# A change to a kernel

A Trainium2 kernel in raw Bass. Each change is traced through the code before it is run; then its result is given, and at the end why.

## The kernel

This version passes the check below. Parts that the changes do not touch are left out, as marked.

~~~python
from contextlib import ExitStack
import concourse.bass as bass
from concourse import mybir
ALU = mybir.AluOpType
ACT = mybir.ActivationFunctionType
F32 = mybir.dt.float32
F32R = mybir.dt.float32r
BF16 = mybir.dt.bfloat16
U8 = mybir.dt.uint8
P = 128
HEAD = 64
PAIR = 2 * HEAD
# ... lines 13 to 15 left out
def graph_attention(nc, x, adj, w0, wo0, w1, wo1, gamma, beta, bias0, bias1, out):
    G, N, D = x.shape
    T = N // P
    K = D // P
    assert T == 2 and K == 2
    INNER0 = w0.shape[1] // 3
    INNER1 = w1.shape[1] // 3
# ... lines 23 to 26 left out
    STEPS = 3
    HEADS = 4
    FIRST_TURN, LAST_TURN = -1, G + 1
    def exists(g):
        return 0 <= g < G
# ... lines 32 to 36 left out
    def steps_before(S):
        n, u = divmod(S, STEPS)
        return 2 * clamp(n) + clamp(n - 1) + (u if exists(n) else 0)
# ... lines 40 to 44 left out
    BANKS = 3
    WARM = (32, 24, 12)
# ... lines 47 to 56 left out
    def filled(n, j):
        return bank_jobs_before(n, j) + 1
    def drained(n, j):
        return bank_jobs_before(n, j) + job_exists(n, j)
# ... lines 61 to 66 left out
    def wait_if(eng, semaphore, count):
        if count > 0:
            eng.wait_ge(semaphore, count)
    x_d = x.rearrange("g (t p) d -> g p t d", p=P)
    adj_d = adj.rearrange("g (t p) m -> g p t m", p=P)
    out_d = out.rearrange("g (t p) d -> g p t d", p=P)
    with ExitStack() as ctx:
# ... lines 74 to 77 left out
        def sem(name):
            return ctx.enter_context(nc.semaphore(name))
# ... lines 80 to 94 left out
        w0_v = slice(2 * INNER0, 3 * INNER0)
        w0_in = w0.rearrange("(k p) c -> p k c", p=P)
        def pair_columns(view, p):
# ... lines 98 to 104 stand in the diff
            (w1_raw, w1_hi, w1_lo),
            (wo1_raw, wo1_hi, wo1_lo),
        ]
        identity = sb("identity", [P, P])
        off_diagonal = sb("off_diagonal", [P, T, N], BF16)
# ... lines 110 to 114 left out
        x_in = sb("x_in", [P, T, D])
# ... lines 116 to 128 left out
        last_residual = sb("last_residual", [P, T, D])
        last_y = sb("last_y", [P, T, D])
# ... lines 131 to 134 left out
        h0T = sb("h0T", [P, K, N])
        h0T_hi = sb("h0T_hi", [P, K, N], F32R)
        h0T_lo = sb("h0T_lo", [P, K, N], F32R)
# ... lines 138 to 143 left out
        values0 = sb("values0", [P, T, INNER0])
        values1 = sb("values1", [P, T, INNER1])
        probs = sb("probs", [P, 2, HEADS, T, N])
        shift = sb("shift", [P, 2, HEADS, T])
        sums = sb("sums", [P, 2, HEADS, T])
        inverse = sb("inverse", [P, 2, HEADS, T])
        probsT = sb("probsT", [P, HEADS, T, N])
        attn0_hi = sb("attn0_hi", [P, PAIRS0, N], F32R)
        attn0_lo = sb("attn0_lo", [P, PAIRS0, N], F32R)
        attn1_hi = sb("attn1_hi", [P, PAIRS1, N], F32R)
        attn1_lo = sb("attn1_lo", [P, PAIRS1, N], F32R)
        head_bank = [bank(f"head{h}") for h in range(HEADS)]
        attended = bank("attended")
        jobs = [bank(f"jobs{b}") for b in range(BANKS)]
        w_loaded = [sem(f"w_loaded{c}") for c in range(len(parts))]
        gamma_beta_loaded = sem("gamma_beta_loaded")
        bias_loaded = sem("bias_loaded")
        x_loaded = sem("x_loaded")
        x_again_loaded = sem("x_again_loaded")
        adj0_loaded = sem("adj0_loaded")
        adj1_loaded = sem("adj1_loaded")
        y_stored = sem("y_stored")
# ... lines 166 to 173 stand in the diff
        relu_stats = sem("relu_stats")
        relu_moments = sem("relu_moments")
# ... lines 176 to 184 left out
        h1_written = sem("h1_written")
        residual0_written = sem("residual0_written")
# ... lines 187 to 192 stand in the diff
        job_drained = [sem(f"job_drained{b}") for b in range(BANKS)]
        scores_done = sem("scores_done")
        scores_taken = sem("scores_taken")
        exps_written = sem("exps_written")
        inverse_written = sem("inverse_written")
        probs_written = sem("probs_written")
        turned_done = sem("turned_done")
        probsT_written = sem("probsT_written")
        attended_done = sem("attended_done")
        attn_high = sem("attn_high")
        attn_low = sem("attn_low")
        last_out0_half_done = sem("last_out0_half_done")
# ... lines 205 to 210 stand in the diff
        block = ctx.enter_context(nc.Block())
        def attention_output(S, tile0, tile1):
            u = S % STEPS
            return tile0[:, 2 * u:2 * u + 2, :] if u < 2 else tile1[:, :, :]
        @block.sync
        def _(sp):
            def load_pair(p):
                raw, loaded = pair_columns(w0_raw, p), pair_columns(w0_in, p)
# ... lines 219 to 225 stand in the diff
                    for p in range(PAIRS0):
                        load_pair(p)
                    sp.dma_start(parts[W0_V][0], w0_in[:, :, w0_v]).then_inc(w_loaded[W0_V], 16)
                if exists(n + 1):
# ... lines 230 to 235 stand in the diff
                    sp.dma_start(bias0_rows[:, :, :], bias0.partition_broadcast(P)).then_inc(bias_loaded, 16)
                    sp.dma_start(bias1_rows[:, :, :], bias1.partition_broadcast(P)).then_inc(bias_loaded, 16)
                if exists(n):
                    wait_if(sp, residual0_written, clamp(n))
                    sp.dma_start(x_again[:, :, :], x_d[n]).then_inc(x_again_loaded, 16)
                if exists(n):
                    wait_if(sp, mask1_written, clamp(n))
                    sp.dma_start(adj1[:, :, :], adj_d[n]).then_inc(adj1_loaded, 16)
# ... lines 244 to 254 left out
        def _(pool):
# ... lines 256 to 262 left out
            pool.affine_select(out=off_diagonal[:, :, :], in_=off_diagonal[:, :, :],
                               compare_op=ALU.not_equal, fill=0.0, base=0, pattern=[[P, T], [-1, N]],
# ... lines 265 to 272 stand in the diff
                pool.wait_ge(inverse_written, HEADS * steps_before(S) + h + 1)
                head = probs[:, S % 2, h, :, :]
                pool.tensor_tensor(head, head, inverse[:, S % 2, h, :].unsqueeze(2).to_broadcast([P, T, N]),
                                   ALU.mult).then_inc(probs_written, 1)
# ... lines 277 to 285 left out
            def scale0(g):
                if not exists(g):
                    return
                pool.wait_ge(x_moments, g + 1)
                pool.tensor_tensor(eps_term[:, 0, :], moments[:, 0, :, 1], eps_tile[:, :], ALU.add)\
                    .then_inc(eps0_written, 1)
                pool.wait_ge(eps0_written, g + 1)
                pool.tensor_tensor(eps_term[:, 3, :], eps_term[:, 0, :], eps_tile[:, :], ALU.mult)\
                    .then_inc(eps_squared_written, 1)
                pool.wait_ge(eps_squared_written, g + 1)
                pool.wait_ge(relu_moments, g + 1)
                pool.tensor_tensor(eps_term[:, 1, :], eps_term[:, 3, :], moments[:, 1, :, 1],
                                   ALU.add).then_inc(var0_written, 1)
                pool.wait_ge(var0_written, g + 1)
                pool.tensor_tensor(ln_scale[:, 0, :], eps_term[:, 1, :], minus_half[:, :],
                                   ALU.pow).then_inc(scale0_written, 1)
            def add_bias0(n):
                if not exists(n):
                    return
                if n == 0:
                    pool.wait_ge(bias_loaded, 16 * 2)
                pool.wait_ge(x_again_loaded, 16 * (n + 1))
                wait_if(pool, job_drained[JOBS["out0", 0][0]], drained(n, ("out0", 0)) if n else 0)
                pool.tensor_tensor(residual0[:, :, :], x_again[:, :, :], bias0_rows[:, :, :],
                                   ALU.add).then_inc(residual0_written, 1)
            def add_bias1(n):
                if not exists(n - 1):
                    return
                pool.wait_ge(job_drained[JOBS["out0", 0][0]], drained(n, ("out0", 0)))
                if exists(n - 2):
# ... lines 316 to 322 stand in the diff
                scale1(n - 1)
                normalize(S, 2)
                normalize(S, 3)
                S = STEPS * n + 1
                add_bias0(n)
# ... lines 328 to 336 stand in the diff
                    break
                S = STEPS * n + 2
                normalize(S, 0)
                normalize(S, 1)
# ... lines 341 to 348 stand in the diff
            scale1(G - 1)
            pool.wait_ge(h1_written, G)
# ... lines 351 to 358 stand in the diff
        @block.scalar
        def _(act):
            act.dma_start(gamma_col[:, :], gamma).then_inc(gamma_beta_loaded, 16)
            act.dma_start(beta_col[:, :], beta).then_inc(gamma_beta_loaded, 16)
            def weights_high(part):
                raw, hi, _ = parts[part]
                act.wait_ge(w_loaded[part], 16 * K if part in W0_QK else 16)
                act.activation(hi, raw, ACT.Copy).then_inc(w_high, 1)
            def exps(S, h):
                if not step_exists(S):
                    return
                act.wait_ge(scores_taken, HEADS * steps_before(S) + h + 1)
                for t in range(T):
                    head = probs[:, S % 2, h, t, :]
                    last = act.activation(head, head, ACT.Exp, bias=shift[:, S % 2, h, t:t + 1], scale=-1.0,
                                          accum_out=sums[:, S % 2, h, t:t + 1])
                last.then_inc(exps_written, 1)
            def copy_turned(S, h):
                if not step_exists(S):
                    return
                act.wait_ge(turned_done, HEADS * steps_before(S) + h + 1)
                wait_if(act, attended_done, steps_before(S))
                act.activation(probsT[:, h, :, :], head_bank[h][:, :].rearrange("p (t n) -> p t n", t=T),
                               ACT.Copy).then_inc(probsT_written, 1)
            def attended_high(S):
                if not step_exists(S):
                    return
                act.wait_ge(attended_done, steps_before(S) + 1)
                act.activation(attention_output(S, attn0_hi, attn1_hi),
                               attended[:, :].rearrange("p (q n) -> p q n", q=2), ACT.Copy).then_inc(attn_high, 1)
            def job(n, j):
                name, p = j
# ... lines 391 to 396 stand in the diff
                    return
                act.wait_ge(job_done[b], filled(n, j))
                if name == "qk0":
                    act.activation(qk0_hi[:, p, :], jobs[b][:, :], ACT.Copy).then_inc(high_written, 1)
                elif name == "qk1":
                    act.activation(qk1_hi[:, p, :], jobs[b][:, :], ACT.Copy).then_inc(high_written, 1)
                elif name == "turn1":
                    act.activation(h1T_hi[:, :, :], jobs[b][:, :].rearrange("p (k n) -> p k n", k=K),
                                   ACT.Relu).then_inc(high_written, 1)
                elif name == "v0":
                    act.activation(values0[:, p, :], jobs[b][:, :], ACT.Copy).then_inc(job_drained[b], 1)
# ... lines 408 to 434 stand in the diff
                for h in range(HEADS):
                    copy_turned(S - 1, h)
                job(n, ("qk1", 0))
                if n < G - 1:
                    exps(S, 2)
                job(n, ("qk1", 1))
                if n == G - 1:
# ... lines 442 to 452 stand in the diff
                job(n, ("turn0", 0))
                job(n, ("v1", 0))
# ... lines 455 to 469 stand in the diff
                copy_turned(S - 1, h)
            attended_high(S - 1)
            for h in range(HEADS):
                exps(S, h)
            job(G - 1, ("v1", 0))
            job(G, ("turn1", 0))
            copy_turned(S, 0)
            copy_turned(S, 1)
            job(G, ("qk1", 0))
            job(G, ("qk1", 1))
            copy_turned(S, 2)
# ... lines 481 to 500 stand in the diff
                    return
                k = S % 2
                mask = mask0 if u < 2 else mask1
                if u == 0:
                    dve.wait_ge(mask0_written, n + 1)
                if u == 2:
                    dve.wait_ge(mask1_written, n)
                wait_if(dve, turned_done, HEADS * steps_before(S - 1))
                for h in heads:
                    dve.wait_ge(scores_done, 2 * steps_before(S) + h // 2 + 1)
                    for t in range(T):
                        last = dve.tensor_tensor_reduce(
                            out=probs[:, k, h, t, :], in0=head_bank[h][:, t * N:(t + 1) * N],
                            in1=mask[:, t, :], scale=-SCALE, scalar=HIGHEST, op0=ALU.add, op1=ALU.min,
                            accum_out=shift[:, k, h, t:t + 1])
                    last.then_inc(scores_taken, 1)
            def invert(S, h):
                if not step_exists(S):
                    return
                dve.wait_ge(exps_written, HEADS * steps_before(S) + h + 1)
                wait_if(dve, probs_written, HEADS * steps_before(S - 1))
                dve.reciprocal(inverse[:, S % 2, h, :], sums[:, S % 2, h, :]).then_inc(inverse_written, 1)
            def attended_low(S):
                if not step_exists(S):
                    return
                dve.wait_ge(attn_high, steps_before(S) + 1)
                dve.tensor_tensor(attention_output(S, attn0_lo, attn1_lo),
                                  attended[:, :].rearrange("p (q n) -> p q n", q=2),
                                  attention_output(S, attn0_hi, attn1_hi).bitcast(F32),
                                  ALU.subtract).then_inc(attn_low, 1)
            def find_moments(source, row, stats_done, moments_done, g):
                for t in range(T):
                    last = dve.bn_stats(stats[:, row, t, :], source[:, t, :])
                last.then_inc(stats_done, 1)
                dve.wait_ge(stats_done, g + 1)
# ... lines 536 to 547 stand in the diff
                                             ALU.subtract, ALU.max)
                last.then_inc(relu_written, 1)
            def norm0_relu(g):
                if not exists(g):
                    return
                dve.wait_ge(relu_written, g + 1)
                find_moments(relu_x, 1, relu_stats, relu_moments, g)
            def norm0_apply(g):
                if not exists(g):
                    return
                dve.wait_ge(scale0_written, g + 1)
                for t in range(T):
                    last = dve.tensor_scalar(h0[:, t, :], relu_x[:, t, :], moments[:, 1, t, 0:1],
                                             ln_scale[:, 0, t:t + 1], ALU.subtract, ALU.mult)
                last.then_inc(h0_written, 1)
# ... lines 563 to 575 left out
            def job(n, j):
# ... lines 577 to 588 left out
                elif name == "turn1":
                    dve.wait_ge(high_written, splits_before(n, j) + 1)
                    dve.scalar_tensor_tensor(out=h1T_lo[:, :, :].rearrange("p k n -> p (k n)"), in0=jobs[b][:, :],
                                             scalar=0.0,
                                             in1=h1T_hi[:, :, :].rearrange("p k n -> p (k n)").bitcast(F32),
                                             op0=ALU.max, op1=ALU.subtract).then_inc(job_drained[b], 1)
                elif name == "turn0":
                    if n == FIRST_TURN:
                        dve.wait_ge(gamma_beta_loaded, 16 * 2)
                    dve.wait_ge(job_done[b], filled(n, j))
# ... lines 599 to 604 stand in the diff
                    dve.wait_ge(residual0_written, n)
                    wait_if(dve, residual1_written, n - 1)
                    dve.tensor_tensor(x_mid[:, :, :], jobs[b][:, :].rearrange("p (t d) -> p t d", t=T),
                                      residual0[:, :, :], ALU.add).then_inc(job_drained[b], 1)
                elif name == "out1":
                    dve.wait_ge(job_done[b], filled(n, j))
                    dve.wait_ge(residual1_written, n - 1)
                    wait_if(dve, y_stored, 16 * clamp(n - 2))
                    dve.tensor_tensor(y[:, :, :], jobs[b][:, :].rearrange("p (t d) -> p t d", t=T),
                                      residual1[:, :, :], ALU.add).then_inc(job_drained[b], 1)
# ... lines 615 to 620 stand in the diff
            def make_mask0(g):
                if not exists(g):
                    return
                if g == 0:
                    dve.wait_ge(constants, 2)
                dve.wait_ge(adj0_loaded, 16 * (g + 1))
                dve.scalar_tensor_tensor(out=mask0[:, :, :], in0=adj0[:, :, :], scalar=-1.0, in1=off_diagonal[:, :, :],
                                         op0=ALU.add, op1=ALU.mult).then_inc(mask0_written, 1)
            def make_mask1(g):
                if not exists(g):
                    return
                if exists(g - 1):
                    dve.wait_ge(scores_taken, HEADS * (steps_before(STEPS * g + 2) + 1))
# ... lines 634 to 651 stand in the diff
                norm1_apply(n - 1)
                if n > 1:
                    job(n, ("qk0", 3))
# ... lines 655 to 691 stand in the diff
                make_mask0(n + 1)
                job(n, ("qk0", 0))
                invert(S, 2)
                invert(S, 3)
                job(n, ("qk0", 1))
# ... lines 697 to 716 left out
            for t in range(T):
                last = dve.bn_aggr(moments[:, 2, t, :], stats[:, 2, t, :])
            last.then_inc(mid_moments, 1)
# ... lines 720 to 723 left out
            job(G, ("turn1", 0))
            make_mask1(G - 1)
            job(G, ("qk1", 0))
            job(G, ("qk1", 1))
# ... lines 728 to 738 stand in the diff
            job(G, ("out1", 0))
# ... lines 740 to 746 stand in the diff
            def attend(S, last_graph=False):
                if not step_exists(S):
                    return
                n, u = divmod(S, STEPS)
                if u == 0:
                    pe.wait_ge(job_drained[JOBS["v0", 0][0]], drained(n, ("v0", 0)))
# ... lines 753 to 759 stand in the diff
                        for e in range(2):
                            if u < 2:
                                c = PAIR * (2 * u + q) + HEAD * e
                                v = values0[:, t, c:c + HEAD]
# ... lines 764 to 770 stand in the diff
                        last.then_inc(last_pair_done, 1)
                last.then_inc(attended_done, 1)
            def score(S):
# ... lines 774 to 776 left out
                for q in range(2):
                    if u < 2:
# ... lines 779 to 781 left out
                        hi, lo = qk0_hi[:, p, :], qk0_lo[:, p, :]
                    else:
                        pe.wait_ge(job_drained[JOBS["qk1", q][0]], drained(n, ("qk1", q)))
                        hi, lo = qk1_hi[:, q, :], qk1_lo[:, q, :]
                    wait_if(pe, probsT_written, HEADS * (steps_before(S - 1) - 1) + 2 * q + 2)
                    if not step_exists(S - 2):
                        wait_if(pe, scores_taken, HEADS * (steps_before(S) - 1) + 2 * q + 2)
                    for t in range(T):
                        for c, (a, k) in enumerate(((hi, hi), (hi, lo), (lo, hi))):
                            for e in range(2):
                                rows = slice(HEAD * e, HEAD * (e + 1))
                                last = pe.matmul(head_bank[2 * q + e][:, t * N:(t + 1) * N],
                                                 a[rows, t * P:(t + 1) * P], k[rows, N:2 * N],
                                                 start=(c == 0), stop=(c == 2))
                    last.then_inc(scores_done, 1)
            def turn_probs(S, in_front=False, heads=range(HEADS)):
# ... lines 798 to 804 stand in the diff
                        wait_if(pe, probsT_written, HEADS * (steps_before(S) - 1) + h + 1)
                    for t in range(T):
                        for c in range(T):
                            last = pe.transpose(head_bank[h][:, c * N + t * P:c * N + (t + 1) * P],
                                                probs[:, S % 2, h, t, c * P:(c + 1) * P], identity[:, :])
                    last.then_inc(turned_done, 1)
            def products(out_ap, left, right, chunks):
                (left_hi, left_lo), (right_hi, right_lo) = left, right
                for c in range(chunks):
                    for m, (a, b) in enumerate(((left_hi, right_hi), (left_hi, right_lo), (left_lo, right_hi))):
                        last = pe.matmul(out_ap, a(c), b(c), start=(c == 0 and m == 0),
                                         stop=(c == chunks - 1 and m == 2))
                return last
            def both(hi, lo, f):
                return (lambda c: f(hi, c)), (lambda c: f(lo, c))
            def job(n, j):
                name, p = j
                b = JOBS[j][0]
                if not job_exists(n, j):
# ... lines 824 to 838 stand in the diff
                elif name == "turn1":
# ... lines 840 to 850 stand in the diff
                    h = both(h0T_hi, h0T_lo, lambda a, c: a[:, c, :])
                    for half in range(2):
                        at = half * INNER0 + p * PAIR
                        last = products(jobs[b][:, half * N:(half + 1) * N],
                                        both(w0_hi, w0_lo, lambda a, c: a[:, c, at:at + PAIR]), h, K)
                elif name == "qk1":
                    h = both(h1T_hi, h1T_lo, lambda a, c: a[:, c, :])
                    for half in range(2):
                        at = half * INNER1 + p * PAIR
                        last = products(jobs[b][:, half * N:(half + 1) * N],
                                        both(w1_hi, w1_lo, lambda a, c: a[:, c, at:at + PAIR]), h, K)
                elif name == "v0":
                    last = products(jobs[b][:, 0:INNER0],
                                    both(h0T_hi, h0T_lo, lambda a, c: a[:, c, p * P:(p + 1) * P]),
                                    both(w0_hi, w0_lo, lambda a, c: a[:, c, 2 * INNER0:3 * INNER0]), K)
                elif name == "v1":
                    for t in range(T):
                        last = products(jobs[b][:, t * INNER1:(t + 1) * INNER1],
# ... lines 869 to 875 left out
                elif name == "out1":
                    for t in range(T):
                        last = products(jobs[b][:, t * D:(t + 1) * D],
                                        both(attn1_hi, attn1_lo, lambda a, c: a[:, c, t * P:(t + 1) * P]),
                                        both(wo1_hi, wo1_lo, lambda a, c: a[:, c, :]), PAIRS1)
                else:
                    h = h0 if name == "turn0" else h1
                    for t in range(T):
                        for k in range(K):
                            last = pe.transpose(jobs[b][:, k * N + t * P:k * N + (t + 1) * P],
                                                h[:, t, k * P:(k + 1) * P], identity[:, :])
                last.then_inc(job_done[b], 1)
            def warm(turns, to):
                for _ in range(turns):
                    pe.transpose(to[:, 0:P], identity[:, :], identity[:, :])
            def last_out0():
                pe.wait_ge(attn_low, steps_before(STEPS * (G - 1) + 1) + 1)
                pe.wait_ge(job_drained[2], bank_jobs_before(G, ("out0", 0)))
                for t in range(T):
                    last = products(jobs[2 - 2 * t][:, t * D:(t + 1) * D],
                                    both(attn0_hi, attn0_lo, lambda a, c: a[:, c, t * P:(t + 1) * P]),
                                    both(wo0_hi, wo0_lo, lambda a, c: a[:, c, :]), PAIRS0)
# ... lines 898 to 925 stand in the diff
                if n == G - 1:
                    break
                S = STEPS * n + 2
# ... lines 929 to 936 stand in the diff
                job(n, ("qk0", 0))
                job(n, ("qk0", 1))
            S = STEPS * G - 1
            attend(S - 2)
# ... lines 941 to 946 left out
            warm(WARM[2], attended)
            job(G, ("turn1", 0))
            turn_probs(S, heads=(0, 1))
            job(G, ("qk1", 0))
# ... lines 951 to 958 stand in the diff
            last_out1()
def kernel(x, adj, L0_gnn_gamma, L0_gnn_beta, L0_gnn_w_qkv, L0_gnn_w_out, L0_gnn_b_out,
# ... lines 961 to 965 left out
    D = x.shape[-1]
# ... lines 967 to 985 left out
~~~

## The check

Each version is built for the chip and then run in the instruction-level simulator with its race detector on. The run must end, and the outputs must be finite and agree with the reference within bounds. A version can fail by a data race, a semaphore race, a deadlock, NaN or inf, wrong values, a read of memory that it has not written, or a refusal by the build. The simulator fills memory that was never written with NaN and refuses most reads of bytes that still belong to an earlier tile. The race detector takes semaphore waits and drains, with what follows from them, as order. Queue order serves between TensorE's matmuls and transposes, except in the row-tile case below; on another engine it does not order a compute instruction's write after an earlier compute instruction's read, whatever the distance. It also counts as data races, when nothing orders them, two engines on one PSUM bank and 32-partition quadrant, reads included; two matmuls from different row tiles of one tiling mode into one bank and quadrant; and two Pool instructions in which different Q7 cores both read or both write the same 16 partitions, the cores being counted from each operand's start partition. A wait on an engine's compute instruction covers its earlier compute instructions. Most reads of SBUF or PSUM bytes last written under another tensor's name are refused, padding included.

## Change 1, to the kernel above

~~~diff
--- before.py
+++ after.py
@@ -98,7 +98,7 @@
             return view[:, :, 0:2 * INNER0].rearrange("p k (h c) -> p k h c", h=2)[:, :, :, p * PAIR:(p + 1) * PAIR]
         W0_QK = [0, 1, 2, 3]
         W0_V, WO0_ALL, W1_ALL, WO1_ALL = range(4, 8)
-        LATE = [W0_V, WO0_ALL, W1_ALL, WO1_ALL]
+        HIGH_ORDER = [0, 1, 2, 3, W0_V, WO0_ALL, W1_ALL, WO1_ALL]
         parts = [(pair_columns(w0_raw, p), pair_columns(w0_hi, p), pair_columns(w0_lo, p)) for p in range(PAIRS0)] + [
             (w0_raw[:, :, w0_v], w0_hi[:, :, w0_v], w0_lo[:, :, w0_v]),
             (wo0_raw, wo0_hi, wo0_lo),
@@ -166,8 +166,7 @@
         cleared = sem("cleared")
         constants = sem("constants")
         w_high = sem("w_high")
-        w_low = sem("w_low")
-        w_low_late = sem("w_low_late")
+        w_low = [sem(f"w_low{c}") for c in range(len(parts))]
         x_stats = sem("x_stats")
         x_moments = sem("x_moments")
         relu_written = sem("relu_written")
@@ -187,6 +186,8 @@
         residual1_written = sem("residual1_written")
         mask0_written = sem("mask0_written")
         mask1_written = sem("mask1_written")
+        first_h0T_written = sem("first_h0T_written")
+        first_h0T_high = sem("first_h0T_high")
         h0T_low = sem("h0T_low")
         high_written = sem("high_written")
         job_done = [sem(f"job_done{b}") for b in range(BANKS)]
@@ -205,6 +206,8 @@
         last_mid_half = sem("last_mid_half")
         last_pair_done = sem("last_pair_done")
         last_pair_high = sem("last_pair_high")
+        last_v1_written = sem("last_v1_written")
+        last_probs_written = sem("last_probs_written")
         last_residual_written = sem("last_residual_written")
         last_out1_done = sem("last_out1_done")
         last_y_written = sem("last_y_written")
@@ -219,7 +222,7 @@
                 for k in range(K):
                     sp.dma_start(raw[:, k], loaded[:, k]).then_inc(w_loaded[p], 16)
             def one_turn(n):
-                if exists(n + 1):
+                if exists(n + 1) and n != 0:
                     wait_if(sp, relu_written, clamp(n + 1))
                     sp.dma_start(x_in[:, :, :], x_d[n + 1]).then_inc(x_loaded, 16)
                 if n == FIRST_TURN:
@@ -230,6 +233,8 @@
                     wait_if(sp, mask0_written, clamp(n + 1))
                     sp.dma_start(adj0[:, :, :], adj_d[n + 1]).then_inc(adj0_loaded, 16)
                 if n == FIRST_TURN:
+                    sp.wait_ge(relu_written, 1)
+                    sp.dma_start(x_in[:, :, :], x_d[1]).then_inc(x_loaded, 16)
                     sp.dma_start(wo0_raw, wo0.rearrange("(k p) c -> p k c", p=P)).then_inc(w_loaded[WO0_ALL], 16)
                     sp.dma_start(w1_raw, w1.rearrange("(k p) c -> p k c", p=P)).then_inc(w_loaded[W1_ALL], 16)
                     sp.dma_start(wo1_raw, wo1.rearrange("(k p) c -> p k c", p=P)).then_inc(w_loaded[WO1_ALL], 16)
@@ -265,8 +270,8 @@
                                channel_multiplier=1).then_inc(constants, 1)
             def weights_low(part):
                 raw, hi, lo = parts[part]
-                pool.wait_ge(w_high, part + 1)
-                pool.tensor_tensor(lo, raw, hi.bitcast(F32), ALU.subtract).then_inc(w_low_late, 1)
+                pool.wait_ge(w_high, HIGH_ORDER.index(part) + 1)
+                pool.tensor_tensor(lo, raw, hi.bitcast(F32), ALU.subtract).then_inc(w_low[part], 1)
             def normalize(S, h):
                 if not step_exists(S):
                     return
@@ -316,7 +321,24 @@
                     pool.wait_ge(job_drained[JOBS["out1", 0][0]], drained(n, ("out1", 0)))
                 pool.tensor_tensor(residual1[:, :, :], x_mid[:, :, :], bias1_rows[:, :, :],
                                    ALU.add).then_inc(residual1_written, 1)
-            for n in range(FIRST_TURN, G):
+            scale0(0)
+            pool.wait_ge(w_low[0], 1)
+            weights_low(1)
+            pool.wait_ge(relu_written, 2)
+            weights_low(3)
+            weights_low(W0_V)
+            for h in range(HEADS):
+                normalize(0, h)
+            scale0(1)
+            normalize(1, 0)
+            normalize(1, 1)
+            add_bias0(0)
+            normalize(1, 2)
+            normalize(1, 3)
+            pool.wait_ge(h0T_low, 2)
+            weights_low(WO0_ALL)
+            weights_low(W1_ALL)
+            for n in range(1, G):
                 S = STEPS * n
                 normalize(S, 0)
                 normalize(S, 1)
@@ -328,9 +350,6 @@
                 normalize(S, 0)
                 normalize(S, 1)
                 scale0(n + 1)
-                if n == FIRST_TURN:
-                    weights_low(W0_V)
-                    weights_low(WO0_ALL)
                 normalize(S, 2)
                 normalize(S, 3)
                 if n == G - 1:
@@ -341,8 +360,7 @@
                 add_bias1(n)
                 normalize(S, 2)
                 normalize(S, 3)
-                if n == 0:
-                    weights_low(W1_ALL)
+                if n == 1:
                     weights_low(WO1_ALL)
             add_bias1(G - 1)
             normalize(STEPS * G - 1, 0)
@@ -351,8 +369,8 @@
             normalize(STEPS * G - 1, 1)
             normalize(STEPS * G - 1, 2)
             normalize(STEPS * G - 1, 3)
-            for h in range(HEADS):
-                normalize(STEPS * G + 2, h)
+            normalize(STEPS * G + 2, 0)
+            normalize(STEPS * G + 2, 1)
             pool.wait_ge(job_drained[JOBS["out0", 0][0]], drained(G, ("out0", 0)))
             pool.tensor_tensor(last_residual[:, :, :], x_mid[:, :, :], bias1_rows[:, :, :],
                                ALU.add).then_inc(last_residual_written, 1)
@@ -391,6 +409,17 @@
                 b = JOBS[j][0]
                 if not job_exists(n, j):
                     return
+                if name == "turn0" and n == FIRST_TURN:
+                    for k in range(K):
+                        if k < K - 1:
+                            act.wait_ge(first_h0T_written, k + 1)
+                        else:
+                            act.wait_ge(job_drained[b], drained(n, j))
+                        last = act.activation(h0T_hi[:, k, :], h0T[:, k, :], ACT.Copy)
+                        if k < K - 1:
+                            last.then_inc(first_h0T_high, 1)
+                    last.then_inc(high_written, 1)
+                    return
                 if name == "turn0":
                     act.wait_ge(job_drained[b], drained(n, j))
                     act.activation(h0T_hi[:, :, :], h0T[:, :, :], ACT.Copy).then_inc(high_written, 1)
@@ -408,27 +437,61 @@
                 else:
                     act.activation(values1[:, :, :], jobs[b][:, :].rearrange("p (t c) -> p t c", t=T),
                                    ACT.Copy).then_inc(job_drained[b], 1)
-            for n in range(FIRST_TURN, G):
+            weights_high(0)
+            weights_high(1)
+            weights_high(2)
+            job(FIRST_TURN, ("turn0", 0))
+            weights_high(3)
+            weights_high(W0_V)
+            job(FIRST_TURN, ("qk0", 0))
+            weights_high(WO0_ALL)
+            job(FIRST_TURN, ("qk0", 1))
+            weights_high(W1_ALL)
+            job(0, ("qk0", 2))
+            exps(0, 0)
+            exps(0, 1)
+            job(0, ("qk0", 3))
+            exps(0, 2)
+            exps(0, 3)
+            job(0, ("v0", 0))
+            exps(1, 0)
+            job(0, ("v0", 1))
+            for h in range(HEADS):
+                copy_turned(0, h)
+            exps(1, 1)
+            job(0, ("turn0", 0))
+            exps(1, 2)
+            attended_high(0)
+            exps(1, 3)
+            job(0, ("qk0", 0))
+            job(0, ("qk0", 1))
+            for h in range(HEADS):
+                copy_turned(1, h)
+            for n in range(1, G):
                 S = STEPS * n
                 attended_high(S - 2)
                 exps(S, 0)
-                job(n, ("qk0", 2))
+                if n > 1:
+                    job(n, ("qk0", 2))
                 exps(S, 1)
-                if n == 0:
-                    job(n, ("qk0", 3))
                 exps(S, 2)
+                if n == 1:
+                    job(n, ("qk0", 2))
                 exps(S, 3)
-                for h in range(HEADS):
-                    copy_turned(S - 1, h)
-                if n != 0:
-                    job(n, ("qk0", 3))
+                if n > 1:
+                    for h in range(HEADS):
+                        copy_turned(S - 1, h)
+                job(n, ("qk0", 3))
                 S = STEPS * n + 1
                 attended_high(S - 2)
-                job(n, ("turn1", 0))
+                if n > 1:
+                    job(n, ("turn1", 0))
                 exps(S, 0)
                 job(n, ("v0", 0))
                 exps(S, 1)
                 job(n, ("v0", 1))
+                if n == 1:
+                    job(n, ("turn1", 0))
                 if n == G - 1:
                     exps(S, 2)
                     exps(S, 3)
@@ -442,11 +505,8 @@
                     break
                 exps(S, 3)
                 S = STEPS * n + 2
-                if n == FIRST_TURN:
-                    for p in W0_QK:
-                        weights_high(p)
-                if n == 0:
-                    weights_high(W1_ALL)
+                if n == 1:
+                    weights_high(WO1_ALL)
                 attended_high(S - 2)
                 exps(S, 0)
                 exps(S, 1)
@@ -455,15 +515,9 @@
                 exps(S, 2)
                 for h in range(HEADS):
                     copy_turned(S - 1, h)
-                if n == FIRST_TURN:
-                    weights_high(W0_V)
                 job(n, ("qk0", 0))
                 exps(S, 3)
-                if n == FIRST_TURN:
-                    weights_high(WO0_ALL)
                 job(n, ("qk0", 1))
-                if n == 0:
-                    weights_high(WO1_ALL)
             S = STEPS * G - 1
             attended_high(S - 2)
             for h in range(HEADS):
@@ -481,20 +535,19 @@
             copy_turned(S, 3)
             for h in range(HEADS):
                 exps(S + 3, h)
-            attended_high(S)
-            job(G, ("v1", 0))
             for h in range(HEADS):
                 copy_turned(S + 3, h)
+            attended_high(S)
             act.wait_ge(last_pair_done, 1)
-            act.activation(attn0_hi[:, 0, :], attended[:, 0:N], ACT.Copy).then_inc(last_pair_high, 1)
+            act.activation(attn0_hi[:, 0, :], jobs[1][:, 0:N], ACT.Copy).then_inc(last_pair_high, 1)
             act.wait_ge(attended_done, steps_before(S + 3) + 1)
             act.activation(attn0_hi[:, 1, :], jobs[0][:, N:2 * N], ACT.Copy).then_inc(attn_high, 1)
         @block.vector
         def _(dve):
             def weights_low(part):
                 raw, hi, lo = parts[part]
-                dve.wait_ge(w_high, part + 1)
-                dve.tensor_tensor(lo, raw, hi.bitcast(F32), ALU.subtract).then_inc(w_low, 1)
+                dve.wait_ge(w_high, HIGH_ORDER.index(part) + 1)
+                dve.tensor_tensor(lo, raw, hi.bitcast(F32), ALU.subtract).then_inc(w_low[part], 1)
             def take_scores(S, heads):
                 n, u = divmod(S, STEPS)
                 if not step_exists(S):
@@ -536,12 +589,15 @@
                 for t in range(T):
                     last = dve.bn_aggr(moments[:, row, t, :], stats[:, row, t, :])
                 last.then_inc(moments_done, 1)
-            def norm0_x(g):
+            def norm0_x_moments(g):
                 if not exists(g):
                     return
                 wait_if(dve, scale0_written, g)
                 dve.wait_ge(x_loaded, 16 * (g + 1))
                 find_moments(x_in, 0, x_stats, x_moments, g)
+            def norm0_x(g):
+                if not exists(g):
+                    return
                 dve.wait_ge(x_moments, g + 1)
                 for t in range(T):
                     last = dve.tensor_scalar(relu_x[:, t, :], x_in[:, t, :], moments[:, 0, t, 0:1], 0.0,
@@ -599,6 +655,8 @@
                     for k in range(K):
                         last = dve.tensor_scalar(h0T[:, k, :], jobs[b][:, k * N:(k + 1) * N], gamma_col[:, k:k + 1],
                                                  beta_col[:, k:k + 1], ALU.mult, ALU.add)
+                        if n == FIRST_TURN and k < K - 1:
+                            last.then_inc(first_h0T_written, 1)
                     last.then_inc(job_drained[b], 1)
                 elif name == "out0":
                     dve.wait_ge(job_done[b], filled(n, j))
@@ -615,6 +673,16 @@
             def h0_low(n):
                 if not exists(n + 1):
                     return
+                if n == FIRST_TURN:
+                    for k in range(K):
+                        if k < K - 1:
+                            dve.wait_ge(first_h0T_high, k + 1)
+                        else:
+                            dve.wait_ge(high_written, 1)
+                        last = dve.tensor_tensor(h0T_lo[:, k, :], h0T[:, k, :], h0T_hi[:, k, :].bitcast(F32),
+                                                 ALU.subtract)
+                    last.then_inc(h0T_low, 1)
+                    return
                 dve.wait_ge(high_written, splits_before(n, ("turn0", 0)) + 1)
                 dve.tensor_tensor(h0T_lo[:, :, :], h0T[:, :, :], h0T_hi[:, :, :].bitcast(F32),
                                   ALU.subtract).then_inc(h0T_low, 1)
@@ -634,18 +702,55 @@
                 dve.wait_ge(adj1_loaded, 16 * (g + 1))
                 dve.tensor_scalar(mask1[:, :, :], adj1[:, :, :], -1.0, -MASKED, ALU.add, ALU.mult)\
                    .then_inc(mask1_written, 1)
-            for n in range(FIRST_TURN, G):
+            norm0_x_moments(0)
+            norm0_x(0)
+            norm0_relu(0)
+            norm0_apply(0)
+            weights_low(0)
+            job(FIRST_TURN, ("turn0", 0))
+            h0_low(FIRST_TURN)
+            weights_low(2)
+            make_mask0(0)
+            norm0_x_moments(1)
+            norm0_x(1)
+            job(FIRST_TURN, ("qk0", 0))
+            job(FIRST_TURN, ("qk0", 1))
+            take_scores(0, (0, 1, 2))
+            invert(0, 0)
+            take_scores(0, (3,))
+            job(0, ("qk0", 2))
+            invert(0, 1)
+            job(0, ("qk0", 3))
+            invert(0, 2)
+            norm0_relu(1)
+            invert(0, 3)
+            take_scores(1, (0, 1, 2, 3))
+            norm0_apply(1)
+            invert(1, 0)
+            job(0, ("turn0", 0))
+            h0_low(0)
+            invert(1, 1)
+            attended_low(0)
+            invert(1, 2)
+            invert(1, 3)
+            make_mask0(1)
+            job(0, ("qk0", 0))
+            job(0, ("qk0", 1))
+            for n in range(1, G):
                 S = STEPS * n
                 attended_low(S - 2)
                 take_scores(S, (0, 1, 2, 3))
                 invert(S, 0)
-                job(n, ("qk0", 2))
-                invert(S, 1)
-                if n == 0:
-                    job(n, ("qk0", 3))
+                if n == 1:
+                    invert(S, 1)
+                else:
+                    job(n, ("qk0", 2))
+                    invert(S, 1)
                 job(n, ("out0", 0))
                 norm1_moments(n)
                 invert(S, 2)
+                if n == 1:
+                    job(n, ("qk0", 2))
                 invert(S, 3)
                 if n == 1:
                     job(n, ("qk0", 3))
@@ -655,37 +760,30 @@
                 S = STEPS * n + 1
                 attended_low(S - 2)
                 take_scores(S, (0, 1))
-                job(n, ("turn1", 0))
+                if n > 1:
+                    job(n, ("turn1", 0))
                 take_scores(S, (2, 3))
                 invert(S, 0)
+                norm0_x_moments(n + 1)
                 norm0_x(n + 1)
                 invert(S, 1)
+                if n == 1:
+                    job(n, ("turn1", 0))
                 norm0_relu(n + 1)
                 make_mask1(n - 1)
                 job(n, ("qk1", 0))
-                if n == 0:
-                    norm0_apply(n + 1)
                 invert(S, 2)
                 job(n, ("qk1", 1))
                 if n == G - 1:
                     break
                 S = STEPS * n + 2
-                if n != 0:
-                    norm0_apply(n + 1)
-                if n == FIRST_TURN:
-                    weights_low(0)
+                norm0_apply(n + 1)
                 invert(S - 1, 3)
                 attended_low(S - 2)
-                if n == FIRST_TURN:
-                    weights_low(1)
                 take_scores(S, (0, 1))
                 job(n, ("turn0", 0))
                 take_scores(S, (2, 3))
-                if n == FIRST_TURN:
-                    weights_low(2)
                 h0_low(n)
-                if n == FIRST_TURN:
-                    weights_low(3)
                 invert(S, 0)
                 invert(S, 1)
                 job(n, ("out1", 0))
@@ -728,11 +826,20 @@
             take_scores(S + 3, (0, 1, 2))
             invert(S + 3, 0)
             take_scores(S + 3, (3,))
-            for h in range(1, HEADS):
+            invert(S + 3, 1)
+            dve.wait_ge(job_done[1], filled(G, ("v1", 0)))
+            dve.tensor_copy(values1[:, :, :], jobs[1][:, :].rearrange("p (t c) -> p t c", t=T))\
+               .then_inc(job_drained[1], 1)
+            for h in (2, 3):
                 invert(S + 3, h)
+                dve.wait_ge(inverse_written, HEADS * steps_before(S + 3) + h + 1)
+                for t in range(T):
+                    last = dve.tensor_scalar(probs[:, (S + 3) % 2, h, t, :], probs[:, (S + 3) % 2, h, t, :],
+                                             inverse[:, (S + 3) % 2, h, t:t + 1], None, ALU.mult)
+                last.then_inc(last_probs_written, 1)
             attended_low(S)
             dve.wait_ge(last_pair_high, 1)
-            dve.tensor_tensor(attn0_lo[:, 0, :], attended[:, 0:N], attn0_hi[:, 0, :].bitcast(F32), ALU.subtract)
+            dve.tensor_tensor(attn0_lo[:, 0, :], jobs[1][:, 0:N], attn0_hi[:, 0, :].bitcast(F32), ALU.subtract)
             dve.wait_ge(attn_high, steps_before(S + 3) + 1)
             dve.tensor_tensor(attn0_lo[:, 1, :], jobs[0][:, N:2 * N], attn0_hi[:, 1, :].bitcast(F32),
                               ALU.subtract).then_inc(attn_low, 1)
@@ -740,7 +847,7 @@
             dve.wait_ge(last_residual_written, 1)
             for t in range(T):
                 dve.wait_ge(last_out1_done, t + 1)
-                dve.tensor_tensor(last_y[:, t, :], jobs[1 - t][:, t * D:(t + 1) * D], last_residual[:, t, :],
+                dve.tensor_tensor(last_y[:, t, :], head_bank[t][:, t * D:(t + 1) * D], last_residual[:, t, :],
                                   ALU.add).then_inc(last_y_written, 1)
         @block.tensor
         def _(pe):
@@ -753,7 +860,8 @@
                     pe.wait_ge(job_drained[JOBS["v0", 1][0]], drained(n, ("v0", 1)))
                 if u == 2:
                     pe.wait_ge(job_drained[JOBS["v1", 0][0]], drained(n, ("v1", 0)))
-                wait_if(pe, attn_low, steps_before(S))
+                if not last_graph:
+                    wait_if(pe, attn_low, steps_before(S))
                 for q in range(2):
                     pe.wait_ge(probsT_written, HEADS * steps_before(S) + 2 * q + 2)
                     for t in range(T):
@@ -764,7 +872,7 @@
                             else:
                                 c = PAIR * q + HEAD * e
                                 v = values1[:, t, c:c + HEAD]
-                            to = jobs[0] if last_graph and q == 1 else attended
+                            to = jobs[1 - q] if last_graph else attended
                             last = pe.matmul(to[HEAD * e:HEAD * (e + 1), q * N:(q + 1) * N], v,
                                              probsT[:, 2 * q + e, t, :], start=(t == 0), stop=(t == T - 1))
                     if last_graph and q == 0:
@@ -798,7 +906,10 @@
                 if not step_exists(S):
                     return
                 for h in heads:
-                    pe.wait_ge(probs_written, HEADS * steps_before(S) + h + 1)
+                    if S == STEPS * G + 2 and h > 1:
+                        pe.wait_ge(last_probs_written, h - 1)
+                    else:
+                        pe.wait_ge(probs_written, HEADS * steps_before(S) + h + 1)
                     if step_exists(S + 1) and not in_front:
                         pe.wait_ge(scores_taken, HEADS * steps_before(S + 1) + h + 1)
                     else:
@@ -824,15 +935,15 @@
                     return
                 if name == "qk0":
                     if n <= 0:
-                        pe.wait_ge(w_low, p + 1)
+                        pe.wait_ge(w_low[p], 1)
                     pe.wait_ge(h0T_low, n + JOBS[j][1] + 1)
                 elif name == "v0":
                     if n == 0:
-                        pe.wait_ge(w_low_late, LATE.index(W0_V) + 1)
+                        pe.wait_ge(w_low[W0_V], 1)
                     pe.wait_ge(h0T_low, n + 1)
                 elif name in ("qk1", "v1"):
                     if n == 1:
-                        pe.wait_ge(w_low_late, LATE.index(W1_ALL) + 1)
+                        pe.wait_ge(w_low[W1_ALL], 1)
                     pe.wait_ge(job_drained[JOBS["turn1", 0][0]], drained(n, ("turn1", 0)))
                 elif name == "turn0":
                     pe.wait_ge(h0_written, n + 2)
@@ -840,11 +951,11 @@
                     pe.wait_ge(h1_written, n)
                 elif name == "out0":
                     if n == 1:
-                        pe.wait_ge(w_low_late, LATE.index(WO0_ALL) + 1)
+                        pe.wait_ge(w_low[WO0_ALL], 1)
                     pe.wait_ge(attn_low, steps_before(STEPS * (n - 1) + 1) + 1)
                 else:
                     if n == 2:
-                        pe.wait_ge(w_low_late, LATE.index(WO1_ALL) + 1)
+                        pe.wait_ge(w_low[WO1_ALL], 1)
                     pe.wait_ge(attn_low, steps_before(STEPS * (n - 1) + 2) + 1)
                 wait_if(pe, job_drained[b], bank_jobs_before(n, j))
                 if name == "qk0":
@@ -898,28 +1009,50 @@
                     last.then_inc(last_out0_half_done if t == 0 else job_done[2], 1)
             def last_out1():
                 pe.wait_ge(attn_low, steps_before(STEPS * G + 2) + 1)
-                pe.wait_ge(job_drained[1], drained(G, ("v1", 0)))
                 for t in range(T):
-                    last = products(jobs[1 - t][:, t * D:(t + 1) * D],
+                    last = products(head_bank[t][:, t * D:(t + 1) * D],
                                     both(attn0_hi, attn0_lo, lambda a, c: a[:, c, t * P:(t + 1) * P]),
                                     both(wo1_hi, wo1_lo, lambda a, c: a[:, c, :]), PAIRS1)
                     last.then_inc(last_out1_done, 1)
             pe.wait_ge(constants, 1)
             warm(WARM[0], jobs[BANKS - 1])
-            for n in range(FIRST_TURN, G):
+            job(FIRST_TURN, ("turn0", 0))
+            warm(WARM[1], jobs[BANKS - 1])
+            job(FIRST_TURN, ("qk0", 0))
+            job(FIRST_TURN, ("qk0", 1))
+            job(0, ("qk0", 2))
+            score(0)
+            job(0, ("qk0", 3))
+            job(0, ("v0", 0))
+            score(1)
+            job(0, ("v0", 1))
+            turn_probs(0)
+            job(0, ("turn0", 0))
+            attend(0)
+            job(0, ("qk0", 0))
+            job(0, ("qk0", 1))
+            turn_probs(1)
+            for n in range(1, G):
                 S = STEPS * n
                 attend(S - 2)
                 score(S)
-                job(n, ("qk0", 2))
-                job(n, ("out0", 0))
+                if n == 1:
+                    job(n, ("out0", 0))
+                    job(n, ("qk0", 2))
+                else:
+                    job(n, ("qk0", 2))
+                    job(n, ("out0", 0))
                 turn_probs(S - 1)
                 job(n, ("qk0", 3))
                 S = STEPS * n + 1
                 attend(S - 2)
                 score(S)
-                job(n, ("turn1", 0))
+                if n > 1:
+                    job(n, ("turn1", 0))
                 job(n, ("v0", 0))
                 job(n, ("v0", 1))
+                if n == 1:
+                    job(n, ("turn1", 0))
                 turn_probs(S - 1)
                 job(n, ("qk1", 0))
                 job(n, ("qk1", 1))
@@ -929,8 +1062,6 @@
                 attend(S - 2)
                 score(S)
                 job(n, ("turn0", 0))
-                if n == FIRST_TURN:
-                    warm(WARM[1], jobs[BANKS - 1])
                 job(n, ("v1", 0))
                 job(n, ("out1", 0))
                 turn_probs(S - 1)
@@ -951,8 +1082,8 @@
             job(G, ("qk1", 1))
             turn_probs(S, heads=(2, 3))
             score(S + 3)
+            job(G, ("v1", 0))
             attend(S)
-            job(G, ("v1", 0))
             turn_probs(S + 3)
             attend(S + 3, last_graph=True)
             job(G, ("out1", 0))
~~~

### Trace

1. The diff, hunk by hunk:
   - `LATE` becomes `HIGH_ORDER`; `w_low` becomes one semaphore per part.
   - New semaphores: `first_h0T_written`, `first_h0T_high`, `last_v1_written` (no printed use), `last_probs_written`.
   - SP: the load of `x_d[1]` into `x_in` moves to the first turn, behind `relu_written` 1.
   - Pool: turns -1 and 0 are unrolled; `normalize(S+3, 2..3)` is removed.
   - Act: turns -1 and 0 are unrolled; the first `turn0` is split by k; turn 1 is reordered; `job(G, v1)` is removed; the first half of the last attention is read from `jobs[1]`.
   - DVE: the same unrolling; `norm0_x` is split; it now copies `values1` at the end and normalizes heads 2 and 3.
   - PE: unrolled; turn 1 runs out0 before qk0 2 and v0 before turn1; at the end v1 goes in front of `attend(S)`; the last attention uses `jobs[1 - q]`, and the last out1 uses `head_bank[t]`.

2. Weight parts. Act calls `weights_high` on 0, 1, 2, 3, W0_V, WO0, W1 and, at n == 1, WO1. That is `HIGH_ORDER`, so `HIGH_ORDER.index(part) + 1` counts correctly. Low parts: DVE does 0 and 2; Pool does 1, 3, W0_V, WO0, W1, WO1. Each `w_low[c]` gets exactly one increment. WO1 sits behind `if n == G - 1: break`, so G must exceed 2; G is not printed.

3. Startup cycle? Act raises w_high to 3 and then waits for `first_h0T_written`. DVE reaches that after `weights_low(0)` (w_high 1) and PE's turn0 (h0_written 1). `h0_low(FIRST_TURN)` follows Act's two copies. Pool needs `w_low[0]`, then `relu_written` 2, which DVE raises in `norm0_x(1)`; that needs x_loaded 32, and SP issues the second load after relu_written 1. No cycle.

4. Does `norm0_x(1)` overwrite `relu_x` while `norm0_apply(0)` reads it? Both are DVE, where queue order is not enough. Between them DVE waits on `job_done` of turn0, which PE issued after `h0_written` 1. Closed. `moments[:, 0]` is covered by `scale0_written` 1 for Pool's reads and `relu_written` 1 for DVE's own.

5. Turn 0. score(0) on PE uses qk0 0 and 1; score(1) comes after qk0 3. For S=1, `scores_taken` must reach 4·0+2q+2 before the bank is overwritten. `turn_probs(0)` waits for scores_taken 5 to 8. DVE's `job(0, turn0)` needs PE's turn0, which stands after `turn_probs(0)`; that needs take_scores(1) and normalize(0, h), both ahead on their engines. Act rewrites `h0T_hi` only behind turn0's drain, and PE's turn0 is issued after v0 1, so earlier readers are covered. Deadlock-free on the printed lines.

6. Turn 1. `out0` needs attn_low 2, and `attended_low(1)` is first in DVE's loop. Among jobs that raise `high_written`, the relative order qk0 2, qk0 3, turn1 is kept. Moving v0 ahead of turn1 is harmless only if their banks differ; the JOBS table is left out, so this stays open and is not counted as a fault. A middle turn, n > 2, changes only the split of `norm0_x`.

7. Tail, G-1 to G. S = 3G-1 has n = G-1, u = 2, hence graph G-2; S+3 = 3G+2 is graph G-1. By `steps_before`, S has index 3G-2 and S+3 has 3G-1. `values1` is a single buffer, `sb("values1", [P, T, INNER1])`.
   - For S, Act's `job(G - 1, ("v1", 0))` fills it, and `attend(S)` reads it as `v = values1[:, t, c:c + HEAD]`.
   - For S+3, `job(G, ("v1", 0))` fills it.

8. Question: what keeps the second fill behind the reads of `attend(S)`? Before the change PE ran `attend(S)` then v1, and Act ran `attended_high(S)` (waiting on `attended_done`) before its copy. Both orders are gone. PE is now `score(S + 3)`, `job(G, ("v1", 0))`, `attend(S)`. DVE does `dve.wait_ge(job_done[1], filled(G, ("v1", 0)))` and then `dve.tensor_copy(values1[:, :, :], ...)`. The v1 increment covers PE work up to v1, while `attend(S)` is issued after it.

9. Could another DVE wait cover `attend(S)`?
   - `take_scores(S + 3)` waits turned_done ≥ 4·(3G-1), which is the transposes of S, and on scores_done from `score(S + 3)`, in front of v1.
   - `invert(S + 3, 1)` waits on `exps_written` and probs_written 4·(3G-1). Act's `exps(S + 3, h)` stand after `copy_turned(S, 3)` but before `attended_high(S)`; Pool's normalize waits only on inverses.
   - `attended_low(S)`, which would carry attended_done through attn_high, stands after the copy on DVE.
   
   None carries the end of `attend(S)`.

10. The reverse direction: `attend(S)` waits on `drained(n, ("v1", 0))` with n = G-1, the earlier fill, so it does not wait for the new copy either. PE's matmuls reading `values1` and DVE's write are thus unordered on every schedule. The Trainium skill says engines run in parallel and synchronize only through semaphores. If DVE got in first, graph G-2 would use graph G-1's values.

11. Other tail places.
   - `attend(S + 3)` writes `jobs[1]` after waiting for drained(G, v1), which DVE's copy increments.
   - The skipped attn_low wait concerns `attended`, which that call no longer writes.
   - DVE's normalization of heads 2 and 3 waits for its own `inverse_written`; PE then waits `last_probs_written` 1 and 2.
   - `head_bank[t]` is rewritten after attn_low, past Act's turned copies.
   - `tensor_copy` from PSUM to fp32 SBUF on VectorE is legal.

12. Weighing: no earlier certain fault was found; the hidden banks and G are only open points. The write to `values1` during `attend(S)` is unordered on every schedule, and the race detector should report it before output values are compared. Forecast: a data race on `values1`.

Verdict before the run: it fails with a data race (chance of passing: 5 in 100).

### Result

The version failed with a data race.

~~~text
RaceCondition: Single-core race (core 0)
WRITE(values1) without proper synchronization with prior op READ(values1) which is PE instruction #9101, but this WRITE is only synchronized with PE instructions through #9100.
Prior Instruction I-21147 :  PE Matmult wait:S[probsT_written]>=378 out=[dt.float32@attended_set:[[512, 64], [1, 256]]] in=[dt.float32@probsT_set:[[2048, 128], [1, 256]], dt.float32@values1_set:[[512, 128], [1, 64]]] start_tensor_calc=True stop_tensor_calc=False tile_size=(128, 64) tile_position=(0, 0) 
Current Instruction I-9654 : DVE TensorCopy wait:S[job_done1]>=128 out=[dt.float32@values1_set:[[512, 128], [1, 512]]] in=[dt.float32@jobs1_set:[[512, 128], [1, 512]]]  update:S[job_drained1]++1
~~~

## Trying a fix

Steps 8 to 10 found it: DVE's `tensor_copy` writes `values1` after `job_done1` 128, covering PE only through #9100. #9101 is in `attend(S)`: `probsT_written` 378 = 4·94 + 2. The copy needs `attended_done` 95; waiting there keeps v1 in front on PE.

~~~diff
--- before.py
+++ after.py
@@ -829,4 +829,5 @@
             invert(S + 3, 1)
             dve.wait_ge(job_done[1], filled(G, ("v1", 0)))
+            dve.wait_ge(attended_done, steps_before(S) + 1)
             dve.tensor_copy(values1[:, :, :], jobs[1][:, :].rearrange("p (t c) -> p t c", t=T))\
                .then_inc(job_drained[1], 1)
~~~

`attended_done` reaches `steps_before(S) + 1` on the last matmul of `attend(S)`, so every read of the old `values1` precedes the copy. The new risk is a cycle, but `attend(S)` needs only the earlier v1 fill, the turned copies of S and the previous `attn_low`, none behind this copy. Only PE raises `attended_done`, in queue order. A second fault in the final steps on `jobs[1]` or `head_bank` remains possible, as the bank table is left out. Chance of passing: 88 in 100.

The patched version passed the check.

The pass confirms the missing order: with the `attended_done` wait the copy follows the last read in `attend(S)`, a cure (not run on a chip). Given up is overlap: DVE's copy, and the work on heads 2 and 3 queued behind it, now wait for `attend(S)`. The run ended, so the added wait made no deadlock.

## Why change 1 failed

The deciding rule, from the check's text and the message: a wait on an engine's compute instruction covers that instruction and its earlier compute instructions, never one issued after it. Before the change, v1 stood after `attend(S)` on PE, and Act copied after `attended_high(S)`, which waits on `attended_done`; either order protected `values1`.

A chip would be exposed too: the Trainium skill calls unsynchronized access by parallel engines a real hazard, and the matmuls could read the wrong graph's values (not run).

The trace in hindsight. Steps 8 to 10 decided it and hold. Step 2's doubt about G is settled: the message's count gives G = 32, above 2. Step 6 left the bank table open; the patched version keeps the same turn-1 order and passes, which settles it for the simulator only. Step 1's `last_v1_written` still has no printed use in the patched version.

To carry over. When a producer job is moved ahead of the consumer of the same single buffer's previous contents, or its copy moves to another engine, list which waits ordered the old writer after the last read, and check that the new writer is still ordered after it: by a wait on that read or, where a compute instruction reads, on a later compute instruction of its engine, or by what follows from other waits and drains.
